# A change to a kernel

A Trainium2 kernel in Tile for eight cores. Each change is traced through the code before it is run; then its result is given, and at the end why.

## The inputs

The reference program's inputs, by name, type and shape, before any split over the cores:

~~~text
x: bfloat16 [8, 2048, 64]
adj: bfloat16 [2048, 2048]
L0_gnn_H: bfloat16 [2048, 64]
L0_gnn_W: bfloat16 [64, 64]
L0_gnn_W_ind: bfloat16 [64, 64]
L0_gnn_a_node: bfloat16 [64]
L0_gnn_a_gn: bfloat16 [64]
L0_gnn_a_ge: bfloat16 [64]
L0_gnn_fcW: bfloat16 [64, 128]
L0_gnn_fcb: bfloat16 [128]
L0_gnn_av: bfloat16 [128]
L1_gnn_W: bfloat16 [64, 64]
L1_gnn_a: bfloat16 [128, 1]
L2_gnn_intervention_value: bfloat16 [1, 64]
L2_gnn_W1: bfloat16 [64, 128]
L2_gnn_b1: bfloat16 [64]
L2_gnn_W2: bfloat16 [64, 64]
L2_gnn_b2: bfloat16 [64]
L3_gnn_embedding: bfloat16 [2048, 16]
L3_gnn_weight: bfloat16 [16, 3, 64, 64]
L3_gnn_bias: bfloat16 [16, 64]
~~~

## The kernel

This version passes the check below.

~~~python
import contextlib
import numpy as np
import ml_dtypes
import concourse.tile as tile
from concourse import mybir
F32 = mybir.dt.float32
BF = mybir.dt.bfloat16
I16 = mybir.dt.int16
A = mybir.AluOpType
AF = mybir.ActivationFunctionType
GROUP = [list(range(8))]
def input_shard_spec():
    return {"x": (("core_a", "core_b", "hbm"), None, None)}
def tpos(s):
    return (s % 2) * 8 + s // 2
def spos(t):
    return (t % 8) * 2 + t // 8
def col(ap):
    return ap.unsqueeze(1)
def bcast(ap, n):
    return ap.unsqueeze(2).to_broadcast([ap.shape[0], ap.shape[1], n])
def flat(ap):
    return ap.rearrange("p a b -> p (a b)")
def kernel(tc, ins, outs):
    nc = tc.nc
    V, S, P, T = nc.vector, nc.scalar, nc.gpsimd, nc.tensor
    cb = np.zeros((128, 3 * 128 + 1024), np.float32)
    cb[:, 0:128] = np.eye(128)
    cb[:, 128:256] = np.triu(np.ones((128, 128)), 1)
    cb[:, 256:384] = np.arange(128)[None, :]
    rst = np.ones(1024)
    rst[::64] = 0
    cb[:, 384:] = rst[None, :]
    cb_d = nc.inline_tensor(cb.astype(ml_dtypes.bfloat16), name="const_bf")
    ci = np.zeros((128, 1024), np.int16)
    ci[:, 0:512] = np.arange(512)[None, :]
    ci[:, 512:] = np.arange(512)[None, :] - 64
    ci_d = nc.inline_tensor(ci, name="const_i16")
    with contextlib.ExitStack() as ctx:
        M = ctx.enter_context(tc.sbuf_pool(name="main", bufs=1))
        def mt(shape, dt, name):
            return M.tile(list(shape), dt, name=name)
        x0 = mt([128, 8, 2, 64], BF, "x0")
        Hb = mt([128, 8, 2, 64], BF, "Hb")
        cbt = mt([128, 3 * 128 + 1024], BF, "cbt")
        cit = mt([128, 1024], I16, "cit")
        xin = ins["x"][0].rearrange("(h q p) f -> h p q f", h=2, p=128)
        Hin = ins["L0_gnn_H"][:, :].rearrange("(h q p) e -> h p q e", h=2, p=128)
        nc.sync.dma_start(x0[:, :, 0, :], xin[0])
        nc.scalar.dma_start(x0[:, :, 1, :], xin[1])
        nc.sync.dma_start(Hb[:, :, 0, :], Hin[0])
        nc.scalar.dma_start(Hb[:, :, 1, :], Hin[1])
        nc.sync.dma_start(cbt[:], cb_d[:, :])
        nc.scalar.dma_start(cit[:], ci_d[:, :])
        x0s = x0[:].rearrange("p q h f -> p (q h) f")
        ident, tri, iota_n, rstm = cbt[:, 0:128], cbt[:, 128:256], cbt[:, 256:384], cbt[:, 384:1408]
        iota_p, iota_pm = cit[:, 0:512], cit[:, 512:1024]
        BD0 = mt([128, 2, 130], BF, "BD0")
        BD1 = mt([128, 2, 65], BF, "BD1")
        ABC = mt([128, 2, 128], BF, "ABC")
        FC = mt([128, 2, 128], BF, "FC")
        W0 = mt([64, 64], BF, "W0")
        W1g = mt([64, 64], BF, "W1g")
        vecs = mt([128, 8], BF, "vecs")
        WA = mt([128, 16, 64], BF, "WA")
        WB = mt([128, 2, 16, 64], BF, "WB")
        BB = mt([128, 8, 64], BF, "BB")
        emb = mt([128, 8, 2, 16], BF, "emb")
        w1 = mt([64, 128], BF, "w1")
        w2 = mt([64, 64], BF, "w2")
        b1s = mt([128, 1], BF, "b1s")
        b2c = mt([64, 1], BF, "b2c")
        b2b = mt([128, 64], BF, "b2b")
        for z in (BD0, BD1, ABC, FC, vecs, WB, BB):
            V.memset(z[:], 0.0)
        nc.scalar.dma_start(W0[:], ins["L0_gnn_W"][:, :])
        for h in range(2):
            hp = slice(64 * h, 64 * h + 64)
            nc.scalar.dma_start(BD0[hp, h, 0:64], ins["L0_gnn_W"][:, :])
            nc.scalar.dma_start(BD0[hp, h, 66:130], ins["L0_gnn_W_ind"][:, :])
        nc.scalar.dma_start(vecs[0:64, 0:1], col(ins["L0_gnn_a_gn"][:]))
        nc.scalar.dma_start(vecs[0:64, 1:2], col(ins["L0_gnn_a_node"][:]))
        G_ = nc.gpsimd
        G_.dma_start(vecs[0:64, 2:3], col(ins["L0_gnn_a_ge"][:]))
        G_.dma_start(vecs[:, 3:4], col(ins["L0_gnn_av"][:]))
        G_.dma_start(vecs[:, 7:8], col(ins["L0_gnn_fcb"][:]))
        for h in range(2):
            G_.dma_start(FC[64 * h:64 * h + 64, h, :], ins["L0_gnn_fcW"][:, :])
        G_.dma_start(vecs[0:64, 5:6], ins["L1_gnn_a"][0:64, :])
        G_.dma_start(vecs[0:64, 6:7], ins["L1_gnn_a"][64:128, :])
        G_.dma_start(W1g[:], ins["L1_gnn_W"][:, :])
        for h in range(2):
            G_.dma_start(BD1[64 * h:64 * h + 64, h, 0:64], ins["L1_gnn_W"][:, :])
        G_.dma_start(w1[:], ins["L2_gnn_W1"][:, :])
        G_.dma_start(w2[:], ins["L2_gnn_W2"][:, :])
        for h in range(2):
            G_.dma_start(b1s[64 * h:64 * h + 64, :], col(ins["L2_gnn_b1"][:]))
        G_.dma_start(b2c[:], col(ins["L2_gnn_b2"][:]))
        G_.dma_start(b2b[:], ins["L2_gnn_b2"][:].unsqueeze(0).to_broadcast([128, 64]))
        Ein = ins["L3_gnn_embedding"][:, :].rearrange("(h q p) d -> h p q d", h=2, p=128)
        for h in range(2):
            G_.dma_start(emb[:, :, h, :], Ein[h])
        embs = emb[:].rearrange("p q h d -> p (q h) d")
        Win = ins["L3_gnn_weight"]
        G_.dma_start(WA[0:64], Win[:, 0].rearrange("d i o -> i d o"))
        G_.dma_start(WA[64:128], Win[:, 1].rearrange("d i o -> i d o"))
        for h in range(2):
            G_.dma_start(WB[64 * h:64 * h + 64, h], Win[:, 2].rearrange("d i o -> i d o"))
        for s in range(8):
            G_.dma_start(BB[16 * s:16 * s + 16, s, :], ins["L3_gnn_bias"][:, :])
        adjT = mt([128, 16, 2048], BF, "adjT")
        for k in range(16):
            nc.sync.dma_start(adjT[:, k, :], ins["adj"][:, k * 128:(k + 1) * 128], transpose=True)
        maskA = mt([128, 8, 2048], BF, "maskA")
        SH = ctx.enter_context(tc.sbuf_pool(name="share", bufs=1))
        ON = SH.tile([128, 16, 512], BF, name="ON", offset=0)
        ONT = SH.tile([128, 64, 128], BF, name="ONT", offset=16384)
        maskB = SH.tile([128, 8, 2048], BF, name="maskB", offset=0)
        def mask(k):
            return maskA[:, k, :] if k < 8 else maskB[:, k - 8, :]
        def emit_mask(k):
            V.tensor_scalar(mask(k), adjT[:, k, :], 0.5, None, A.is_gt)
        xa = mt([128, 16, 64], F32, "xa")
        hin = mt([128, 16, 64], BF, "hin")
        eps_c = mt([128, 1], F32, "eps_c")
        one_c = mt([128, 1], F32, "one_c")
        mone_c = mt([128, 1], F32, "mone_c")
        ones = mt([128, 1], BF, "ones")
        V.memset(eps_c[:], 1e-5)
        V.memset(one_c[:], 1.0)
        V.memset(mone_c[:], -1.0)
        V.memset(ones[:], 1.0)
        LNP = ctx.enter_context(tc.sbuf_pool(name="lnp", bufs=1))
        def layernorm(xs):
            st = LNP.tile([128, 16, 6], F32, name="ln_st")
            ms = LNP.tile([128, 16], F32, name="ln_ms")
            d = LNP.tile([128, 16], F32, name="ln_d")
            m2 = LNP.tile([128, 16], F32, name="ln_m2")
            nb = LNP.tile([128, 16], F32, name="ln_nb")
            xc = LNP.tile([128, 10, 64], F32, name="ln_xc")
            for s in range(16):
                V.bn_stats(st[:, s, :], xs[:, s, :])
            V.tensor_tensor(d[:], st[:, :, 1], st[:, :, 4], A.subtract)
            V.tensor_tensor(m2[:], st[:, :, 2], st[:, :, 5], A.add)
            V.tensor_tensor(d[:], d[:], d[:], A.mult)
            V.scalar_tensor_tensor(d[:], d[:], 16.0, m2[:], A.mult, A.add)
            V.tensor_tensor(ms[:], st[:, :, 1], st[:, :, 4], A.add)
            S.activation(d[:], d[:], AF.Ln, scale=1.0 / 64, bias=eps_c[:])
            S.activation(d[:], d[:], AF.Exp, scale=-0.5)
            for c in range(2):
                cs = slice(5 * c, 5 * c + 5)
                V.scalar_tensor_tensor(xc[:, cs, :], bcast(ms[:, cs], 64), -0.5, xs[:, cs, :], A.mult, A.add)
            V.scalar_tensor_tensor(nb[:], ms[:], -0.5, d[:], A.mult, A.mult)
            for c in range(2):
                cs = slice(5 * c, 5 * c + 5)
                V.scalar_tensor_tensor(hin[:, cs, :], xc[:, cs, :], 0.0, bcast(d[:, cs], 64), A.max, A.mult)
            for s in range(10, 16):
                S.activation(hin[:, s, :], xs[:, s, :], AF.Relu, bias=nb[:, s:s + 1], scale=d[:, s:s + 1])
        def transpose_hin(PS, dst):
            tp = PS.tile([128, 8, 128], BF, name="tr")
            for q in range(8):
                T.transpose(tp[:, q, :], flat(hin[:, 2 * q:2 * q + 2, :]), ident)
            V.tensor_copy(dst[:, 0:4, :], tp[:, 0:4, :])
            S.copy(dst[:, 4:8, :], tp[:, 4:8, :])
        with contextlib.ExitStack() as l0:
            L = l0.enter_context(tc.sbuf_pool(name="l0", bufs=1))
            LW = l0.enter_context(tc.sbuf_pool(name="l0w", bufs=2))
            PS = l0.enter_context(tc.psum_pool(name="ps0", bufs=1))
            def p_small(shape, dt=F32):
                return PS.tile(shape, dt, name="sm", bufs=2)
            def p_big():
                return PS.tile([128, 1024], F32, name="dp", bufs=2)
            layernorm(x0s)
            Hm = L.tile([128, 16, 64], BF, name="Hm")
            OE = L.tile([128, 8, 512], BF, name="OE")
            cum = L.tile([128, 16, 64], BF, name="cum")
            Rk = L.tile([128, 16, 64], BF, name="Rk")
            cnt = L.tile([128, 16], BF, name="cnt")
            end = L.tile([128, 16], F32, name="end")
            npj = L.tile([128, 64], F32, name="npj")
            V.tensor_scalar(Hm[:], Hb[:].rearrange("p q h e -> p (q h) e"), 0.0, None, A.is_gt)
            V.tensor_tensor_scan(flat(cum[:]), rstm, flat(Hm[:]), 0.0, A.mult, A.add)
            V.tensor_copy(cnt[:], cum[:, :, 63])
            stp = p_small([128, 16])
            T.matmul(stp[:], tri, cnt[:], start=True, stop=True)
            V.tensor_tensor(end[:], stp[:], cnt[:], A.add)
            V.scalar_tensor_tensor(Rk[:], cum[:], -65.0, Hm[:], A.add, A.mult)
            def structure(q):
                Cm = LW.tile([128, 2, 512], BF, name="Cm")
                npp = p_small([128, 8])
                for h in range(2):
                    s = 2 * q + h
                    V.tensor_scalar(Cm[:, h, :], iota_p, end[:, s:s + 1], None, A.is_ge)
                    for k in range(4):
                        T.matmul(npp[:, 4 * h + k:4 * h + k + 1], Cm[:, h, 128 * k:128 * k + 128], ones[:], start=True, stop=True)
                S.copy(npj[:, 8 * q:8 * q + 8], npp[:])
                tro = PS.tile([128, 8, 128], BF, name="tr")
                for j in range(8 * q, 8 * q + 8):
                    V.tensor_scalar(ONT[:, j, :], iota_n, npj[:, j:j + 1], None, A.is_equal)
                    T.transpose(tro[:, j - 8 * q, :], ONT[:, j, :], ident)
                S.copy(flat(ON[:, 2 * q:2 * q + 2, :]), flat(tro[:]))
                oep = PS.tile([128, 512], F32, name="oe")
                for h in range(2):
                    s = 2 * q + h
                    T.matmul(oep[64 * h:64 * h + 64, :], cnt[:, s:s + 1].to_broadcast([128, 64]), Cm[:, h, :], start=True, stop=False)
                    T.matmul(oep[64 * h:64 * h + 64, :], Rk[:, s, :], ON[:, s, :], start=False, stop=True)
                V.tensor_tensor(OE[:, q, :], oep[:], iota_pm, A.is_equal)
            wtp = p_small([64, 64], BF)
            T.transpose(wtp[:], W0[:], ident[0:64, 0:64])
            wt = L.tile([64, 2, 64], BF, name="wt")
            for d in range(2):
                V.tensor_copy(wt[:, d, :], wtp[:])
            fp = p_small([128, 2])
            T.matmul(fp[:], flat(wt[:]), vecs[0:64, 0:2], start=True, stop=True)
            for h in range(2):
                hp = slice(64 * h, 64 * h + 64)
                V.tensor_copy(BD0[hp, h, 64:66], fp[hp, 0:2])
            hT = L.tile([128, 8, 128], BF, name="hT")
            HN = L.tile([128, 16, 64], BF, name="HN")
            GN2 = L.tile([128, 16, 2], BF, name="GN2")
            WH = L.tile([128, 16, 65], BF, name="WH")
            XI = L.tile([128, 16, 65], BF, name="XI")
            sraw = L.tile([128, 16], F32, name="sraw")
            wnode = L.tile([128, 16], F32, name="wnode")
            PAIR = L.tile([128, 16, 2, 64], BF, name="PAIR")
            P.memset(GN2[:], 0.0)
            P.memset(XI[:], 1.0)
            transpose_hin(PS, hT)
            for u in range(4):
                pp = p_big()
                for i in range(2):
                    T.matmul(pp[:, 512 * i:512 * i + 260], hT[:, 2 * u + i, :], flat(BD0[:]), start=True, stop=True)
                pv = pp[:].rearrange("p (i c) -> p i c", c=512)[:, :, 0:260].rearrange("p i (s c) -> p i s c", c=130)
                ss = slice(4 * u, 4 * u + 4)
                o4 = lambda ap: ap.rearrange("p (i s) c -> p i s c", s=2)
                S.copy(o4(HN[:, ss, :]), pv[:, :, :, 0:64])
                V.tensor_copy(o4(GN2[:, ss, 0:1]), pv[:, :, :, 64:65])
                V.tensor_copy(sraw[:, ss].rearrange("p (i s) -> p i s", s=2), pv[:, :, :, 65])
                S.copy(o4(XI[:, ss, 0:64]), pv[:, :, :, 66:130])
            V.scalar_tensor_tensor(sraw[:], sraw[:], 0.2, sraw[:], A.mult, A.max)
            S.activation(wnode[:], sraw[:], AF.Exp)
            V.tensor_tensor(WH[:, :, 0:64], HN[:], bcast(wnode[:], 64), A.mult)
            V.tensor_copy(WH[:, :, 64], wnode[:])
            ap = p_small([128, 65])
            for s in range(16):
                for h in range(2):
                    T.matmul(ap[64 * h:64 * h + 64, :], Hm[:, s, :], WH[:, s, :], start=(s == 0), stop=(s == 15))
            rden = L.tile([128, 1], F32, name="rden")
            agg = L.tile([128, 64], F32, name="agg")
            ah = L.tile([128, 128], BF, name="ah")
            mn = L.tile([128, 64], F32, name="mn0")
            V.reciprocal(rden[:], ap[:, 64:65])
            V.tensor_scalar(agg[:], ap[:, 0:64], rden[:], None, A.mult)
            V.tensor_copy(ah[:, 0:64], agg[:])
            V.tensor_scalar(mn[:], agg[:], 0.0, None, A.min)
            S.activation(mn[:], mn[:], AF.Exp)
            V.scalar_tensor_tensor(ah[:, 64:128], mn[:], -1.0, agg[:], A.add, A.max)
            tp2 = p_small([128, 64], BF)
            T.transpose(tp2[:], ah[0:64, :], ident[0:64, 0:64])
            ahT = L.tile([128, 2, 64], BF, name="ahT")
            for d in range(2):
                V.tensor_copy(ahT[:, d, :], tp2[:])
            fcb = L.tile([128, 1], F32, name="fcb")
            V.tensor_copy(fcb[:], vecs[:, 7:8])
            V.tensor_scalar(vecs[:, 4:5], vecs[:, 3:4], -1.0, None, A.mult)
            up = p_small([128, 128])
            T.matmul(up[:], FC[:, 1, :], flat(ahT[:]), start=True, stop=True)
            th = L.tile([128, 128], BF, name="th0")
            S.activation(th[:], up[:], AF.Tanh, bias=fcb[:])
            sp = p_small([128, 2])
            T.matmul(sp[:, 0:1], th[:], vecs[:, 3:4], start=True, stop=True)
            T.matmul(sp[:, 1:2], flat(ahT[:]), vecs[:, 2:3], start=True, stop=True)
            RE = L.tile([128, 2, 128], BF, name="RE")
            RS = L.tile([128, 2, 2], BF, name="RS")
            P.memset(RE[:], 0.0)
            P.memset(RS[:], 0.0)
            for h in range(2):
                hp = slice(64 * h, 64 * h + 64)
                V.tensor_scalar(RE[hp, h, 0:64], agg[hp, :], -1.0, None, A.mult)
                V.tensor_copy(RE[hp, h, 64:128], agg[hp, :])
                V.tensor_copy(RS[hp, h, 0:1], sp[hp, 1:2])
                S.activation(RS[hp, h, 1:2], sp[hp, 0:1], AF.Exp)
            rg = L.tile([128, 16], F32, name="rg")
            for u in range(8):
                structure(u)
                zp = p_small([128, 8, 2])
                dpf = p_big()
                dp = dpf[:].rearrange("p (j c) -> p j c", c=128)
                for jj in range(8):
                    j = 8 * u + jj
                    s, k = j // 4, j % 4
                    kb = slice(128 * k, 128 * k + 128)
                    T.matmul(zp[:, jj, :], OE[:, s // 2, kb], RS[:, s % 2, :], start=True, stop=False)
                    T.matmul(zp[:, jj, :], ON[:, s, kb], GN2[:, s, :], start=False, stop=True)
                    T.matmul(dp[:, jj, :], OE[:, s // 2, kb], RE[:, s % 2, :], start=(jj % 4 == 0), stop=False, skip_group_check=True)
                    T.matmul(dp[:, jj, 0:64], ON[:, s, kb], HN[:, s, :], start=False, stop=True, skip_group_check=True)
                beta = LW.tile([128, 8], F32, name="beta")
                ese = LW.tile([128, 8], BF, name="ese")
                S.activation(beta[:], zp[:, :, 0], AF.Tanh, scale=0.5)
                V.tensor_scalar(beta[:], beta[:], 0.5, 0.5, A.mult, A.add)
                V.tensor_copy(ese[:], zp[:, :, 1])
                qa = LW.tile([128, 8, 64], BF, name="qa")
                S.activation(qa[:], dp[:, :, 64:128], AF.Identity, bias=one_c[:])
                t1 = LW.tile([128, 8, 64], BF, name="t1")
                V.tensor_tensor(t1[:], dp[:, :, 0:64], bcast(beta[:], 64), A.mult)
                V.tensor_tensor(qa[:], qa[:], t1[:], A.add)
                V.tensor_scalar(t1[:], qa[:], 1.0, None, A.min)
                S.activation(t1[:], t1[:], AF.Exp, bias=mone_c[:])
                V.tensor_tensor(qa[:], qa[:], t1[:], A.max)
                Vt = LW.tile([128, 8, 65], BF, name="Vt")
                P.tensor_copy(Vt[:, :, 64], ese[:])
                P.tensor_tensor(Vt[:, :, 0:64], qa[:], bcast(ese[:], 64), A.mult)
                gp = p_small([128, 2, 65])
                for si in range(2):
                    s = 2 * u + si
                    for k in range(4):
                        T.matmul(gp[:, si, :], ONT[:, 4 * s + k, :], Vt[:, 4 * si + k, :], start=(k == 0), stop=(k == 3))
                gs = slice(2 * u, 2 * u + 2)
                V.reciprocal(rg[:, gs], gp[:, :, 64])
                gtmp = LW.tile([128, 2, 64], F32, name="gtmp")
                V.tensor_tensor(gtmp[:], gp[:, :, 0:64], bcast(rg[:, gs], 64), A.mult)
                V.tensor_scalar(PAIR[:, gs, 1, :], gtmp[:], -1.0, None, A.add)
            rd = L.tile([128, 16], F32, name="rd")
            cg = L.tile([128, 16], F32, name="cg")
            df = WH[:, :, 0:64]
            xi = xa
            for g in range(4):
                ip = p_small([128, 4, 65])
                for si in range(4):
                    t = tpos(4 * g + si)
                    for k in range(16):
                        T.matmul(ip[:, si, :], adjT[:, k, t * 128:t * 128 + 128], XI[:, spos(k), :], start=(k == 0), stop=(k == 15))
                gs = slice(4 * g, 4 * g + 4)
                V.tensor_scalar(rd[:, gs], ip[:, :, 64], 1.0, None, A.max)
                V.reciprocal(rd[:, gs], rd[:, gs])
                V.tensor_tensor(PAIR[:, gs, 0, :], ip[:, :, 0:64], bcast(rd[:, gs], 64), A.mult)
                P.tensor_tensor(df[:, gs, :], PAIR[:, gs, 1, :], PAIR[:, gs, 0, :], A.subtract)
                P.tensor_tensor(xi[:, gs, :], PAIR[:, gs, 0, :], x0s[:, gs, :], A.add)
                tpp = PS.tile([128, 8, 128], BF, name="tr")
                for si in range(4):
                    T.transpose(tpp[:, si, :], PAIR[:, 4 * g + si].rearrange("p k f -> p (k f)"), ident)
                PT = LW.tile([128, 512], BF, name="PT")
                V.tensor_copy(PT[:].rearrange("p (s n) -> p s n", n=128), tpp[:, 0:4, :])
                upp = p_big()
                thp = LW.tile([128, 2, 512], BF, name="Cm")
                for k2 in range(2):
                    T.matmul(upp[:, 512 * k2:512 * k2 + 512], FC[:, k2, :], PT[:], start=True, stop=True)
                S.activation(thp[:], upp[:].rearrange("p (k n) -> p k n", k=2), AF.Tanh, bias=fcb[:])
                dps = PS.tile([128, 4], F32, name="oe")
                for si in range(4):
                    T.matmul(dps[:, si:si + 1], thp[:, 1, 128 * si:128 * si + 128], vecs[:, 3:4], start=True, stop=False)
                    T.matmul(dps[:, si:si + 1], thp[:, 0, 128 * si:128 * si + 128], vecs[:, 4:5], start=False, stop=True)
                S.activation(cg[:, gs], dps[:], AF.Tanh, scale=0.5)
                V.tensor_scalar(cg[:, gs], cg[:, gs], 0.5, 0.5, A.mult, A.add)
                for s in range(4 * g, 4 * g + 4):
                    V.scalar_tensor_tensor(xa[:, s, :], df[:, s, :], cg[:, s:s + 1], xi[:, s, :], A.mult, A.add)
            W1T = mt([128, 2, 64], BF, "W1T")
            W2T = mt([128, 64], BF, "W2T")
            MT = mt([128, 64], BF, "MT")
            b1a = mt([128, 1], F32, "b1a")
            b1b = mt([128, 1], F32, "b1b")
            wtp = p_small([64, 64], BF)
            T.transpose(wtp[:], W1g[:], ident[0:64, 0:64])
            wt1 = L.tile([64, 2, 64], BF, name="wt1")
            for d in range(2):
                V.tensor_copy(wt1[:, d, :], wtp[:])
            fp = p_small([128, 2])
            T.matmul(fp[:], flat(wt1[:]), vecs[0:64, 5:7], start=True, stop=True)
            for h in range(2):
                hp = slice(64 * h, 64 * h + 64)
                V.tensor_copy(BD1[hp, h, 64:65], fp[hp, 1:2])
                V.tensor_copy(ABC[hp, h, :], fp[hp, 0:1].to_broadcast([64, 128]))
            w1d = L.tile([64, 2, 2, 64], BF, name="w1d")
            w2d = L.tile([64, 2, 64], BF, name="w2d")
            for d in range(2):
                V.tensor_copy(w1d[:, :, d, :], w1[:].rearrange("o (k i) -> o k i", k=2))
                V.tensor_copy(w2d[:, d, :], w2[:])
            tpa = p_small([128, 3, 64], BF)
            for k in range(2):
                T.transpose(tpa[:, k, :], flat(w1d[:, k]), ident[0:64, 0:64])
            T.transpose(tpa[:, 2, :], flat(w2d[:]), ident[0:64, 0:64])
            V.tensor_copy(W1T[:], tpa[:, 0:2, :])
            V.tensor_copy(W2T[:], tpa[:, 2, :])
            mp = p_small([128, 65])
            T.matmul(mp[:, 0:64], flat(w2d[:]), W1T[0:64, 0, :], start=True, stop=True)
            w1vd = L.tile([64, 2, 64], BF, name="w1vd")
            for d in range(2):
                V.tensor_copy(w1vd[:, d, :], W1T[0:64, 0, :])
            T.matmul(mp[:, 64:65], flat(w1vd[:]), b2c[:], start=True, stop=True)
            V.tensor_copy(MT[:], mp[:, 0:64])
            V.tensor_copy(b1a[:], b1s[:])
            V.tensor_tensor(b1b[:], b1a[:], mp[:, 64:65], A.add)
            V.tensor_tensor(WA[0:64], WA[0:64], WB[0:64, 0], A.subtract)
            for h in range(2):
                hb = slice(64 * h, 64 * h + 64)
                V.tensor_scalar(WB[hb, h], WB[hb, h], 2.0, None, A.mult)
            EB = mt([128, 16, 64], F32, "EB")
            eT = L.tile([128, 2, 128], BF, name="eT")
            for g in range(2):
                tpe = p_small([128, 128], BF)
                T.transpose(tpe[:], flat(embs[:, 8 * g:8 * g + 8, :]), ident)
                V.tensor_copy(eT[:, g, :], tpe[:])
                bp = p_small([128, 512])
                T.matmul(bp[:], eT[:, g, :], flat(BB[:]), start=True, stop=True)
                S.copy(EB[:, 8 * g:8 * g + 8, :], bp[:].rearrange("p (s o) -> p s o", o=64))
            for k in range(16):
                emit_mask(k)
        with tc.sbuf_pool(name="l1", bufs=1) as L, tc.sbuf_pool(name="l1w", bufs=4) as LW:
            layernorm(xa[:])
            hT = L.tile([128, 8, 128], BF, name="hT1")
            Gb = L.tile([128, 16, 128], BF, name="Gb")
            RP = L.tile([128, 16, 65], BF, name="RP")
            Kj = L.tile([128, 16], F32, name="Kj")
            F2 = L.tile([128, 16], F32, name="F2")
            with tc.psum_pool(name="psd", bufs=1) as PS:
                transpose_hin(PS, hT)
                hr = PS.tile([128, 4, 512], F32, name="hr")
                for q in range(8):
                    T.matmul(hr[:, q // 2, 130 * (q % 2):130 * (q % 2) + 130], hT[:, q, :], flat(BD1[:]), start=True, stop=True)
                hv = hr[:, :, 0:260].rearrange("p b (s c) -> p b s c", c=65)
                b4 = lambda ap: ap.rearrange("p (b s) -> p b s", s=4)
                S.activation(b4(Kj[:]), hv[:, :, :, 64], AF.Exp, scale=0.8)
                for h in range(2):
                    abp = PS.tile([128, 1024], F32, name="abp")
                    for c in range(2):
                        T.matmul(abp[:, 512 * c:512 * c + 512], ABC[:, h, :], flat(hT[:, 4 * c:4 * c + 4, :]), start=True, stop=True)
                    S.activation(flat(Gb[:, 8 * h:8 * h + 8, :]), abp[:], AF.Exp, scale=0.8)
                S.activation(b4(F2[:]), hv[:, :, :, 64], AF.Exp, scale=0.2)
                V.tensor_copy(RP[:, :, 64], F2[:])
                for b in range(4):
                    V.tensor_tensor(RP[:, 4 * b:4 * b + 4, 0:64], hv[:, b, :, 0:64], bcast(F2[:, 4 * b:4 * b + 4], 64), A.mult)
            with tc.psum_pool(name="pse", bufs=1) as PS:
                op = PS.tile([128, 3, 512], F32, name="op")
                Gf = flat(Gb[:])
                first = True
                for i, k in enumerate(range(16)):
                    s = spos(k)
                    pt = LW.tile([128, 2048], BF, name="pt")
                    act = i % 2 == 1
                    if act:
                        S.activation(pt[:], Gf, AF.Relu, bias=mone_c[:], scale=Kj[:, s:s + 1])
                    else:
                        V.tensor_scalar(pt[:], Gf, Kj[:, s:s + 1], 1.0, A.mult, A.max)
                    (P if i % 4 == 1 else V).tensor_tensor(pt[:], pt[:], mask(k), A.mult)
                    for m in ([pt[:], mask(k)] if act else [pt[:]]):
                        for so in range(16):
                            t = tpos(so)
                            b, c = so // 7, so % 7
                            T.matmul(op[:, b, 65 * c:65 * c + 65], m[:, 128 * t:128 * t + 128], RP[:, s, :], start=(first and c == 0), stop=(k == 15), skip_group_check=True)
                        first = False
                rr = L.tile([128, 16], F32, name="rr")
                hp_ = L.tile([128, 16, 64], F32, name="hp_")
                ex = L.tile([128, 16, 64], F32, name="ex1")
                for b in range(3):
                    n = min(7, 16 - 7 * b)
                    bs = slice(7 * b, 7 * b + n)
                    ov = op[:, b, 0:65 * n].rearrange("p (s c) -> p s c", c=65)
                    V.reciprocal(rr[:, bs], ov[:, :, 64])
                    V.tensor_tensor(hp_[:, bs, :], ov[:, :, 0:64], bcast(rr[:, bs], 64), A.mult)
                    S.activation(ex[:, bs, :], hp_[:, bs, :], AF.Exp)
                    V.scalar_tensor_tensor(xa[:, bs, :], hp_[:, bs, :], 0.0, xa[:, bs, :], A.max, A.add)
                    V.tensor_scalar(ex[:, bs, :], ex[:, bs, :], 1.0, -1.0, A.min, A.add)
                    V.tensor_tensor(xa[:, bs, :], xa[:, bs, :], ex[:, bs, :], A.add)
        with tc.sbuf_pool(name="l2", bufs=1) as L, tc.sbuf_pool(name="l2w", bufs=2) as LW:
            layernorm(xa[:])
            nc.sync.dma_start(hin[0:1, 0, :], ins["L2_gnn_intervention_value"][:, :])
            vT = L.tile([128, 8, 128], BF, name="vT")
            bb16 = b2b[:].unsqueeze(1).to_broadcast([128, 16, 64])
            with tc.psum_pool(name="psg", bufs=1) as PS:
                transpose_hin(PS, vT)
                P.tensor_tensor(xa[:], xa[:], bb16, A.add)
                vcur, hprev = hin, flat(vT[:])
                for st in range(3):
                    vn = L.tile([128, 16, 64], BF, name=f"vn{st}")
                    hn = L.tile([128, 1024], BF, name=f"hn{st}")
                    for c in range(2):
                        cs = slice(512 * c, 512 * c + 512)
                        ep = PS.tile([128, 512], F32, name="ep", bufs=2)
                        for s in range(16):
                            k = tpos(s)
                            for h in range(2):
                                T.matmul(ep[64 * h:64 * h + 64, :], vcur[:, s, :], adjT[:, k, 1024 * h + 512 * c:1024 * h + 512 * c + 512], start=(s == 0), stop=(s == 15))
                        eb = LW.tile([128, 512], BF, name="eb")
                        V.tensor_copy(eb[:, 0:256], ep[:, 0:256])
                        S.copy(eb[:, 256:512], ep[:, 256:512])
                        for h in range(2):
                            hb = slice(64 * h, 64 * h + 64)
                            hp2 = PS.tile([128, 512], F32, name=f"hp2{h}")
                            T.matmul(hp2[hb, :], W1T[hb, 0, :] if st == 0 else MT[hb, :], hprev[hb, cs], start=True, stop=False)
                            T.matmul(hp2[hb, :], W1T[hb, 1, :], eb[hb, :], start=False, stop=True)
                            bias = b1a if st == 0 else b1b
                            if h == 0:
                                V.tensor_scalar(hn[hb, cs], hp2[hb, :], bias[hb, :], 0.0, A.add, A.max)
                            else:
                                S.activation(hn[hb, cs], hp2[hb, :], AF.Relu, bias=bias[hb, :])
                        for h in range(2):
                            hb = slice(64 * h, 64 * h + 64)
                            vp = PS.tile([128, 4, 64], F32, name=f"vp{h}")
                            for qq in range(4):
                                T.matmul(vp[:, qq, :], hn[hb, 512 * c + 128 * qq:512 * c + 128 * qq + 128], W2T[hb, :], start=True, stop=True)
                            so = slice(8 * c + h, 8 * c + h + 7, 2)
                            if st < 2:
                                V.tensor_tensor(vn[:, so, :], vp[:], bb16[:, 0:4, :], A.add)
                            else:
                                V.tensor_tensor(xa[:, so, :], xa[:, so, :], vp[:], A.add)
                    vcur, hprev = vn, hn[:]
        with tc.sbuf_pool(name="l3", bufs=1) as L, tc.sbuf_pool(name="l3w", bufs=3) as LW:
            HY = L.tile([128, 16, 2, 64], BF, name="HY")
            layernorm(xa[:])
            P.tensor_copy(HY[:, :, 0, :], hin[:])
            P.tensor_tensor(xa[:], xa[:], EB[:], A.add)
            X1T = L.tile([128, 16, 128], BF, name="X1T")
            ZT = L.tile([128, 8, 128], BF, name="ZT")
            every = L.tile([128, 8, 16, 64], BF, name="every")
            mine = L.tile([128, 16, 64], BF, name="mine")
            with tc.psum_pool(name="psh", bufs=1) as PS:
                yp = PS.tile([128, 16, 64], F32, name="yp")
                for s in range(16):
                    for so in range(16):
                        t = tpos(so)
                        T.matmul(yp[:, so, :], adjT[:, tpos(s), t * 128:t * 128 + 128], hin[:, s, :], start=(s == 0 and so % 8 == 0), stop=(s == 15), skip_group_check=True)
                V.tensor_copy(HY[:, 0:8, 1, :], yp[:, 0:8, :])
                S.copy(HY[:, 8:16, 1, :], yp[:, 8:16, :])
                for c in range(2):
                    zq = PS.tile([128, 512], F32, name="zq", bufs=2)
                    for s in range(16):
                        k = tpos(s)
                        for h in range(2):
                            T.matmul(zq[64 * h:64 * h + 64, :], HY[:, s, 1, :], adjT[:, k, 1024 * h + 512 * c:1024 * h + 512 * c + 512], start=(s == 0), stop=(s == 15))
                    V.tensor_copy(ZT[:, 4 * c:4 * c + 4, :], zq[:].rearrange("p (q n) -> p q n", n=128))
                    tpx = PS.tile([128, 8, 128], BF, name="tpx", bufs=2)
                    for si in range(8):
                        T.transpose(tpx[:, si, :], HY[:, 8 * c + si].rearrange("p k f -> p (k f)"), ident)
                    S.copy(X1T[:, 8 * c:8 * c + 8, :], tpx[:])
            groups = [(0, 4), (4, 8), (8, 12), (12, 14), (14, 15), (15, 16)]
            with tc.psum_pool(name="psi", bufs=1) as PS, tc.collective(replica_groups=GROUP, shared_outs=[every[:]], sems=len(groups)) as cc:
                WAf = flat(WA[:])
                ov = outs[0][:, :, :].rearrange("b (h q p) f -> h q p b f", h=2, p=128)
                for gi, (s0, s1) in enumerate(groups):
                    rp = PS.tile([128, 4, 64], F32, name="rp", bufs=2)
                    for s in range(s0, s1):
                        yp = PS.tile([128, 16, 64], F32, name="yy", bufs=3)
                        yf = flat(yp[:])
                        for c in range(2):
                            cs = slice(512 * c, 512 * c + 512)
                            T.matmul(yf[:, cs], X1T[:, s, :], WAf[:, cs], start=True, stop=False)
                            T.matmul(yf[:, cs], ZT[:, s // 2, :], flat(WB[:, s % 2])[:, cs], start=False, stop=True)
                        zz = LW.tile([128, 16, 64], BF, name="zz")
                        if s % 3 == 1:
                            yb = LW.tile([128, 16, 64], BF, name="yb")
                            S.copy(yb[:], yp[:])
                            P.tensor_tensor(zz[:], yb[:], bcast(embs[:, s, :], 64), A.mult)
                        else:
                            V.tensor_tensor(zz[:], yp[:], bcast(embs[:, s, :], 64), A.mult)
                        for d in range(16):
                            T.matmul(rp[:, s - s0, :], ident, zz[:, d, :], start=(d == 0), stop=(d == 15))
                    gs = slice(s0, s1)
                    V.tensor_tensor(mine[:, gs, :], rp[:, 0:s1 - s0, :], xa[:, gs, :], A.add)
                    n = cc.remote_dma_broadcast_einops(every[:, :, gs, :].rearrange("p r s f -> p r (s f)"), flat(mine[:, gs, :]), remote_sem=cc.sems[gi], repeat="R p f -> S p R f")
                    cc.wait_inc(cc.sems[gi], n, acquire=[every[:]])
                    for s in range(s0, s1):
                        [nc.sync, nc.scalar][s % 2].dma_start(ov[s % 2, s // 2], every[:, :, s, :])
~~~

## The check

Each version is built for the chip and then run in the instruction-level simulator with its race detector on. The run must end, and the outputs must be finite and agree with the reference within bounds. A version can fail by a data race, a semaphore race, a deadlock, NaN or inf, wrong values, a read of memory that it has not written, or a refusal by the build. The simulator fills memory that was never written with NaN and refuses most reads of bytes that still belong to an earlier tile. Tile gives a tile its slot at its first write; tiles of one tag take their slots in the order in which the code first writes them, while other ready work may be reordered; a deadlock over slots is found when the kernel is built.

## Change 1, to the kernel above

~~~diff
--- before.py
+++ after.py
@@ -185,8 +185,10 @@
             T.matmul(stp[:], tri, cnt[:], start=True, stop=True)
             V.tensor_tensor(end[:], stp[:], cnt[:], A.add)
             V.scalar_tensor_tensor(Rk[:], cum[:], -65.0, Hm[:], A.add, A.mult)
-            def structure(q):
-                Cm = LW.tile([128, 2, 512], BF, name="Cm")
+            cms, vts = {}, {}
+            def count_pairs(q):
+                Cm = LW.tile([128, 2, 512], BF, name="Cm", bufs=4)
+                cms[q] = Cm
                 npp = p_small([128, 8])
                 for h in range(2):
                     s = 2 * q + h
@@ -194,17 +196,22 @@
                     for k in range(4):
                         T.matmul(npp[:, 4 * h + k:4 * h + k + 1], Cm[:, h, 128 * k:128 * k + 128], ones[:], start=True, stop=True)
                 S.copy(npj[:, 8 * q:8 * q + 8], npp[:])
+            def one_hot_nodes(q):
                 tro = PS.tile([128, 8, 128], BF, name="tr")
                 for j in range(8 * q, 8 * q + 8):
                     V.tensor_scalar(ONT[:, j, :], iota_n, npj[:, j:j + 1], None, A.is_equal)
                     T.transpose(tro[:, j - 8 * q, :], ONT[:, j, :], ident)
                 S.copy(flat(ON[:, 2 * q:2 * q + 2, :]), flat(tro[:]))
+            def one_hot_edges(q):
                 oep = PS.tile([128, 512], F32, name="oe")
                 for h in range(2):
                     s = 2 * q + h
-                    T.matmul(oep[64 * h:64 * h + 64, :], cnt[:, s:s + 1].to_broadcast([128, 64]), Cm[:, h, :], start=True, stop=False)
+                    T.matmul(oep[64 * h:64 * h + 64, :], cnt[:, s:s + 1].to_broadcast([128, 64]), cms[q][:, h, :], start=True, stop=False)
                     T.matmul(oep[64 * h:64 * h + 64, :], Rk[:, s, :], ON[:, s, :], start=False, stop=True)
                 V.tensor_tensor(OE[:, q, :], oep[:], iota_pm, A.is_equal)
+            count_pairs(0)
+            count_pairs(1)
+            one_hot_nodes(0)
             wtp = p_small([64, 64], BF)
             T.transpose(wtp[:], W0[:], ident[0:64, 0:64])
             wt = L.tile([64, 2, 64], BF, name="wt")
@@ -223,8 +230,8 @@
             sraw = L.tile([128, 16], F32, name="sraw")
             wnode = L.tile([128, 16], F32, name="wnode")
             PAIR = L.tile([128, 16, 2, 64], BF, name="PAIR")
-            P.memset(GN2[:], 0.0)
-            P.memset(XI[:], 1.0)
+            V.memset(GN2[:], 0.0)
+            V.memset(XI[:, :, 64], 1.0)
             transpose_hin(PS, hT)
             for u in range(4):
                 pp = p_big()
@@ -272,8 +279,8 @@
             T.matmul(sp[:, 1:2], flat(ahT[:]), vecs[:, 2:3], start=True, stop=True)
             RE = L.tile([128, 2, 128], BF, name="RE")
             RS = L.tile([128, 2, 2], BF, name="RS")
-            P.memset(RE[:], 0.0)
-            P.memset(RS[:], 0.0)
+            V.memset(RE[:], 0.0)
+            V.memset(RS[:], 0.0)
             for h in range(2):
                 hp = slice(64 * h, 64 * h + 64)
                 V.tensor_scalar(RE[hp, h, 0:64], agg[hp, :], -1.0, None, A.mult)
@@ -281,8 +288,7 @@
                 V.tensor_copy(RS[hp, h, 0:1], sp[hp, 1:2])
                 S.activation(RS[hp, h, 1:2], sp[hp, 0:1], AF.Exp)
             rg = L.tile([128, 16], F32, name="rg")
-            for u in range(8):
-                structure(u)
+            def pairs(u):
                 zp = p_small([128, 8, 2])
                 dpf = p_big()
                 dp = dpf[:].rearrange("p (j c) -> p j c", c=128)
@@ -310,16 +316,29 @@
                 Vt = LW.tile([128, 8, 65], BF, name="Vt")
                 P.tensor_copy(Vt[:, :, 64], ese[:])
                 P.tensor_tensor(Vt[:, :, 0:64], qa[:], bcast(ese[:], 64), A.mult)
+                vts[u] = Vt
+            def node_sums(u):
                 gp = p_small([128, 2, 65])
                 for si in range(2):
                     s = 2 * u + si
                     for k in range(4):
-                        T.matmul(gp[:, si, :], ONT[:, 4 * s + k, :], Vt[:, 4 * si + k, :], start=(k == 0), stop=(k == 3))
+                        T.matmul(gp[:, si, :], ONT[:, 4 * s + k, :], vts[u][:, 4 * si + k, :], start=(k == 0), stop=(k == 3))
                 gs = slice(2 * u, 2 * u + 2)
                 V.reciprocal(rg[:, gs], gp[:, :, 64])
                 gtmp = LW.tile([128, 2, 64], F32, name="gtmp")
                 V.tensor_tensor(gtmp[:], gp[:, :, 0:64], bcast(rg[:, gs], 64), A.mult)
                 V.tensor_scalar(PAIR[:, gs, 1, :], gtmp[:], -1.0, None, A.add)
+            for u in range(10):
+                if u + 2 < 8:
+                    count_pairs(u + 2)
+                if u < 8:
+                    one_hot_edges(u)
+                if u + 1 < 8:
+                    one_hot_nodes(u + 1)
+                if u < 8:
+                    pairs(u)
+                if 0 <= u - 1 < 8:
+                    node_sums(u - 1)
             rd = L.tile([128, 16], F32, name="rd")
             cg = L.tile([128, 16], F32, name="cg")
             df = WH[:, :, 0:64]
~~~

### Trace

1. The hunks, in order.
 - Hunk 1: `structure` becomes `count_pairs`, with `Cm` in `LW` going from the default 2 slots to `bufs=4`; new dictionaries `cms` and `vts`.
 - Hunk 2: splits off `one_hot_nodes` (tag `tr`, `ONT`, `ON`) and `one_hot_edges` (tag `oe`, `OE`, reads `cms[q]`); hoists `count_pairs(0)`, `count_pairs(1)`, `one_hot_nodes(0)`.
 - Hunk 3: the `GN2` and `XI` memsets move to VectorE; `XI` only in column 64.
 - Hunk 4: the `RE` and `RS` memsets move to VectorE.
 - Hunk 5: the loop body becomes `pairs(u)`.
 - Hunk 6: `vts[u] = Vt`, `node_sums(u)` reads `vts[u]`, and a pipelined loop of 10 trips.

2. Are the 4 slots of `Cm` enough in order? The prologue writes Cm0 and Cm1. Trip 0 writes Cm2, then `one_hot_edges(0)` reads Cm0, so three are live. Trip 2 writes Cm4 into slot 0, whose last reader is edges(0) in trip 0. Trip 5 writes Cm7; trips 6 and 7 write none. Every reused slot's readers stand earlier in the code, so no slot cycle forms here.

3. Is each moved read preceded by its write? `one_hot_nodes(0)` needs `npj[:, 0:8]`, written by `S.copy(npj[:, 8 * q:8 * q + 8], npp[:])` in `count_pairs(0)`. `one_hot_edges(u)` needs `ON[:, 2u]` and `ON[:, 2u+1]` from `one_hot_nodes(u)`: the prologue for u=0, trip u-1 afterwards. Trip 3 runs counts 5, edges 3, nodes 4, pairs 3, sums 2. Trip 7 runs edges 7, pairs 7, sums 6. Trip 8 runs sums 7; in trip 9 the test `0 <= 8 < 8` is false. All indices 0..7 occur once in each function.

4. Does holding `Vt` one trip longer deadlock? It has 2 slots: pairs(1) takes the second, node_sums(0) follows in the same trip, and pairs(2) reuses the first. Its readers are already issued, so this closes on `node_sums(u - 1)` coming before the next `pairs`.

5. PSUM: `sm` 2 banks, `dp` 2 x 2 banks, `tr` 1 bank (8 x 128 x 2 = 2048 bytes) and `oe` 1 bank make 8, unchanged. `npp` is read out by `S.copy` at once. `tro` of node group 0 is read into `ON` before `transpose_hin` takes `tr`. `zp` is fully read by `beta` and `ese` inside `pairs`, so `gp` finds a slot. Accumulation groups keep their order within each tile.

6. Does `XI` now hold unwritten bytes? `V.memset(XI[:, :, 64], 1.0)` writes the 16 last columns, and `S.copy(o4(XI[:, ss, 0:64]), ...)` for u=0..3 writes the other 64 columns of all 16 rows. Nothing is left. The other memsets cover whole tiles in SBUF, which VectorE may write; Tile generates the order against their readers.

7. Is there SBUF space for 4096 more bytes? The Trainium skill's SBUF page gives 224 KiB active per partition and about 208 KiB (212992 bytes) usable after the descriptor scratch. The growth comes in layer 0, where main, share, lnp, l0 and l0w are all open. With each tile padded to 32 bytes, `main`:
 - x0, Hb, cbt, cit: 8960.
 - BD0 544, BD1 288, ABC 512, FC 512, W0 128, W1g 128, vecs 32: 11104.
 - WA 2048, WB 4096, BB 1024, emb 512: 18784.
 - w1 256, w2 128, b1s 32, b2c 32, b2b 128: 19360.
 - adjT 65536, maskA 32768: 117664.
 - xa 4096, hin 2048, four constants 128: 123936.
 - W1T 256, W2T 128, MT 128, b1a and b1b 64, EB 4096: 128608.

8. `share` spans 32768, giving 161376. `lnp` holds 384 + 4 x 64 + 2560 = 3200, giving 164576.

9. `l0`: Hm, OE, cum, Rk 14336; cnt, end, npj 352; wt 256; hT and HN 4096; GN2 64; WH and XI 4160; sraw and wnode 128; PAIR 4096; that is 27488. rden, agg, ah, mn0, ahT, fcb, th0 add 1344; RE and RS 544; rg, rd, cg 192; wt1, w1d, w2d, w1vd, eT 1792. Total 31360.

10. `l0w`: Cm 4 x 2048 = 8192; beta 64; ese 64; qa 2048; t1 2048; Vt 2 x 1056 = 2112; gtmp 1024; PT 2048. Total 17600; with two `Cm` slots it was 13504.

11. The sum before is 164576 + 31360 + 13504 = 209440, which fits with 3552 to spare. The sum after is 213536, over 212992 by 544 bytes. Could padding alone cause the excess? Padding comes to 442 bytes (BD0 24, BD1 28, vecs 16, b1s and b2c 60, the constants 114, b1a and b1b 56, rden and fcb 56, RS 24, ese 32, Vt 32). Unpadded the sum is 213094, still 102 over. The excess does not rest on padding.

12. Could the pools share bytes and escape this? The five pools are open together, each name is its own tag, and the code overlays `maskB` on `ON` and `ONT` by explicit offsets, reuses `WH` as `df`, and reuses tag `Cm` for `thp`. Those lines point to space that is not reclaimed from dead tiles while a pool is open. The exact limit the builder applies is not printed; the Trainium skill says about 208 KiB.

13. `thp = LW.tile([128, 2, 512], BF, name="Cm")` still asks for the default 2 slots on a tag now asked for with 4. How the builder treats that is not shown, so no weight rests on it; two live `thp` tiles fit either count.

14. Weighing: order, slots, PSUM and initialisation all close. The space sum is the one fault found, it is met at build time before any run, and it would hold on every schedule. The margin is thin and the limit approximate, so doubt remains. The forecast is that the build refuses the kernel for lack of SBUF; should it fit, the riskiest new access is the late read of `vts[u]`, closed by `node_sums(u - 1)` standing ahead of the next `pairs`.

Verdict before the run: the build refuses it (chance of passing: 42 in 100).

### Result

The version was refused by the build.

~~~text
AssertionError: In a pool, same tags must have the same bufs, align_bytes and offset, but bufs 2 != 4 or align_bytes 32 != 32 or offset None != None for Cm
~~~

## Trying a fix

The message says that tiles of one tag in a pool must agree on `bufs`, and names tag `Cm`: 2 against 4. In `LW`, opened with `bufs=2`, `count_pairs` now asks for `name="Cm", bufs=4`, while `thp` still takes tag `Cm` at the default 2. The `bufs=4` line set it off. The other numbers agree: 32 and 32, None and None. Both requests need one count. Keeping the written order, with its lead of two groups, needs three slots: `count_pairs(u + 2)` runs before `one_hot_edges(u)`, so groups u, u+1 and u+2 are live, and group u+3 comes after group u's last reader. By steps 7 to 10, four slots total 213536 bytes against about 212992; three total 211488. So 3 on both lines keeps the lead of two groups. Tags `tr`, `oe` and `sm` ask for equal counts everywhere.

~~~diff
--- before.py
+++ after.py
@@ -188,5 +188,5 @@
             cms, vts = {}, {}
             def count_pairs(q):
-                Cm = LW.tile([128, 2, 512], BF, name="Cm", bufs=4)
+                Cm = LW.tile([128, 2, 512], BF, name="Cm", bufs=3)
                 cms[q] = Cm
                 npp = p_small([128, 8])
@@ -362,5 +362,5 @@
                 V.tensor_copy(PT[:].rearrange("p (s n) -> p s n", n=128), tpp[:, 0:4, :])
                 upp = p_big()
-                thp = LW.tile([128, 2, 512], BF, name="Cm")
+                thp = LW.tile([128, 2, 512], BF, name="Cm", bufs=3)
                 for k2 in range(2):
                     T.matmul(upp[:, 512 * k2:512 * k2 + 512], FC[:, k2, :], PT[:], start=True, stop=True)
~~~

Both requests for `Cm` then carry 3, so the assertion holds. The slot of group u+3 is freed by `one_hot_edges(u)`, which stands one trip earlier, and `thp` finds all groups read. The space total leaves 1504 bytes under the approximate limit. The remaining risk is a fault behind the build's refusal, such as a tighter space limit or a wait in the pipelined loop; slots of `sm`, `tr` and `Vt` close in code order. Chance of passing: 87 in 100.

The patched version passed the check.

The run confirms that equal counts end the refusal and that three slots carry the pipeline in the simulator; the patched version was not run on a chip. The patch cures the fault and adds no order beyond the slot reuse. It gives up the fourth slot of `Cm`, not the lead of two groups. Whether four slots would fit is not shown; a name of its own for `thp` would also end the mismatch, but its two slots would add 4096 bytes, which by the same sum is 217632 with four `Cm` slots and 215584 with three, both above 212992; that was not run.

## Why change 1 failed

The deciding rule is the one that the message states: within a pool, a tag has a single slot count, alignment and offset. A differently named variable is no exception, since the `name=` string is the tag. Before the change neither request gave a count, so both took the default of `LW` and agreed without anyone having to match them. The message gives no line; the request that disagrees is the first `thp`, since the eight requests of `count_pairs` stand before it and all ask for 4.

On a chip. The build refuses this version, so no program exists and nothing reaches a chip.

The trace in hindsight. The forecast of a refusal was right, but by a wrong cause: the build stopped on unequal `bufs`, not on lost space. Step 13 named the deciding mismatch and set it aside with "no weight rests on it". Step 14 is false in "The space sum is the one fault found", read as the reason for the refusal "for lack of SBUF". Its claim that the slots "all close" holds for their order, not for the counts asked of the tag.

The sums of steps 7 to 11 recount correctly: 213536 bytes, 544 above 212992. Step 12 rests on two guesses: that dead tiles give back no space while the pool is open, and that the builder's limit is about 208 KiB. The patched version drops one slot of 2048 bytes, so the same sum becomes 211488 and fits by 1504. Its pass therefore does not test either guess, and whether the failing version with both counts at 4 would fit is not run.

To carry over. When a change gives a tile tag its own `bufs`, find each other `tile` call in that pool with the same name, including differently named variables that borrow the tag, and check that it asks for the same count.
